# A change to a kernel

A Trainium2 kernel in Tile. Each change is traced through the code before it is run; then its result is given, and at the end why.

## The reference

~~~python
import numpy as np
import jax
import jax.numpy as jnp
def _softmax(x, axis=-1):
    return jax.nn.softmax(x, axis=axis)
def _gelu(x):
    return jax.nn.gelu(x, approximate=True)
def _silu(x):
    return jax.nn.silu(x)
def _sigmoid(x):
    return jax.nn.sigmoid(x)
def _layernorm(x, axis=-1, eps=1e-05):
    m = jnp.mean(x, axis=axis, keepdims=True)
    v = jnp.var(x, axis=axis, keepdims=True)
    return (x - m) / jnp.sqrt(v + eps)
def _scatter_add(tgt, idx, src, axis=0):
    return tgt.at[idx].add(src)
def _segment_sum(src, seg, n):
    return jax.ops.segment_sum(src, seg, n)
kernel_name = 'mk_cond_resid_d1_seqx_r2_c37050'
def setup_inputs(seed: int=0):
    np.random.seed(seed)
    _w = jnp.asarray
    def _rec_inputs():
        import jax
        import jax.numpy as jnp
        _rk = jax.random.key(seed)
        x = 7.22e-05 + 1 * jax.random.normal(jax.random.fold_in(_rk, 1), (8, 512, 1024), jnp.float32)
        _lenS = 512 - jax.random.randint(jax.random.fold_in(_rk, 7), (8,), 0, max(1, 512 // 4) + 1, jnp.int32)
        _lenS2 = 512 - jax.random.randint(jax.random.fold_in(_rk, 8), (8,), 0, max(1, 512 // 4) + 1, jnp.int32)
        cond_2048 = jax.random.bernoulli(jax.random.fold_in(_rk, 11), 0.5063, (8, 1024)).astype(jnp.float32)
        return (x, cond_2048)
    x, cond_2048 = _rec_inputs()
    def _L0_cond_setup():
        import jax, jax.numpy as jnp
        import numpy as np
        NH = 8
        NEG = -1e+30
        key = jax.random.key(seed)
        k1, k2, k3, k4 = jax.random.split(key, 4)
        B, D, T = (4, 512, 1024)
        x = jax.random.normal(k1, (B, D, T), dtype=jnp.float32)
        mask = jax.random.randint(k2, (B, T), 0, 2).astype(jnp.float32)
        lim = float(np.sqrt(6.0 / (D + D)))
        Wq = jax.random.uniform(k3, (D, D), dtype=jnp.float32, minval=-lim, maxval=lim)
        Wo = jax.random.uniform(k4, (D, D), dtype=jnp.float32, minval=-lim, maxval=lim)
        return {'x': x, 'mask': mask, 'Wq': Wq, 'Wo': Wo}
    _L0_cond_all = _L0_cond_setup()
    _L0_cond_in = {k: v for k, v in _L0_cond_all.items() if k in ('Wq', 'Wo')}
    del _L0_cond_all
    return {'x': x, 'cond_2048': cond_2048, 'L0_cond_Wq': _L0_cond_in['Wq'], 'L0_cond_Wo': _L0_cond_in['Wo']}
def reference(x, cond_2048, L0_cond_Wq, L0_cond_Wo):
    import jax
    import jax.numpy as jnp
    def _L0_cond_ref(x, mask, Wq, Wo):
        import jax, jax.numpy as jnp
        import numpy as np
        NH = 8
        NEG = -1e+30
        B, D, T = x.shape
        dk = D // NH
        scale = 1.0 / jnp.sqrt(jnp.asarray(dk, x.dtype))
        xt = jnp.transpose(x, (0, 2, 1))
        q = xt @ Wq.T
        qh = q.reshape(B, T, NH, dk).transpose(0, 2, 1, 3)
        scores = scale * jnp.einsum('bhqd,bhkd->bhqk', qh, qh)
        cmask = mask[:, None, None, :]
        rmask = mask[:, None, :, None]
        logits = (scores * cmask + (1.0 - cmask) * NEG) * rmask
        attn = jax.nn.softmax(logits, axis=-1)
        ctx = jnp.einsum('bhqk,bhkd->bhqd', attn, qh)
        ctx = ctx.transpose(0, 2, 1, 3).reshape(B, T, D)
        out = ctx @ Wo.T
        return jnp.transpose(out, (0, 2, 1))
    x = x + _L0_cond_ref(x, cond_2048, L0_cond_Wq, L0_cond_Wo)
    return x
_drawn_inputs = setup_inputs
def setup_inputs(seed=0):
    import zlib
    import numpy as np
    out = dict(_drawn_inputs(seed))
    spreads = {}
    factors = {}
    for name, (base, spread) in spreads.items():
        noise = np.random.default_rng([zlib.crc32(name.encode()), seed]).standard_normal(out[name].shape)
        drawn = base * np.exp(spread * noise) if base else spread * noise
        out[name] = jnp.asarray(drawn.astype(out[name].dtype))
    for name, factor in factors.items():
        out[name] = (out[name] * factor).astype(out[name].dtype)
    return out
~~~

## The kernel

This version passes the check below. Parts that the changes do not touch are left out, as marked.

~~~python
import math
from collections import deque
from contextlib import ExitStack
import concourse.bass as bass
import concourse.tile as tile
from concourse import mybir
from concourse.masks import make_identity
from concourse._compat import with_exitstack
F32 = mybir.dt.float32
I32 = mybir.dt.int32
AF = mybir.ActivationFunctionType
ALU = mybir.AluOpType
AX = mybir.AxisListType
PSUM = bass.MemoryType.PSUM
DRAM = bass.MemoryType.DRAM
NH = 8
NEG = -1e30
BIG = 3.0e38
Q = 32
NK = 576
TINY = 1e-26
@with_exitstack
def attention_of_all_tokens(ctx, tc, x, mask, out, ident, wqT, woT):
    nc = tc.nc
    B, D, T = x.shape
    P = 128
    DK = D // NH
    SCALE = 1.0 / math.sqrt(DK)
    ND = D // P
    NT = T // P
    NB = 512
# ... lines 32 to 34 left out
    sb = ctx.enter_context(tc.tile_pool(name="gsb", bufs=2))
    ps = ctx.enter_context(tc.tile_pool(name="gps", bufs=2, space=PSUM))
    dr = ctx.enter_context(tc.tile_pool(name="gdr", bufs=2, space=DRAM))
    def bank(name):
        return ps.tile([P, NB], F32, tag="t", name=name, bufs=4)
    xs, cqs, ncs, npens = {}, {}, {}, {}
    def load_batch(b):
        xs[b] = []
        for c in range(ND):
            xt = sb.tile([P, T], F32, tag="x", name=f"x_{b}_{c}", bufs=ND)
            nc.sync.dma_start(xt, x[b, c * P : (c + 1) * P, :])
            xs[b].append(xt)
    def load_mask(b):
        cq = sb.tile([P, NT], F32, tag="cq", name=f"cq_{b}")
        with nc.allow_non_contiguous_dma(reason="a column of the mask"):
# ... lines 50 to 62 left out
    def prep_tasks(b, pr):
        nm = f"{b}_{pr}"
        qT = sb.tile([P, T], F32, tag="qT", name=f"qT_{nm}", bufs=1)
        def project(n):
            cols = slice(n * NB, (n + 1) * NB)
            pq = bank(f"pq_{nm}_{n}")
# ... lines 69 to 79 left out
            for h in range(2):
                rows = slice(h * DK, (h + 1) * DK)
# ... lines 82 to 85 left out
                k2 = sb.tile([P, NB], F32, tag="k2", name=f"k2_{nm}_{h}", bufs=3)
                nc.gpsimd.tensor_tensor(k2, q2[:, 0:NB], ncs[b], ALU.mult)
                q2s[b, pr, h], k2s[b, pr, h] = q2, k2
        def values():
            v = sb.tile([P, T], F32, tag="v", name=f"v_{nm}", bufs=1)
            nc.vector.transpose(
                v.rearrange("p (j b) -> p b j", j=Q), qT.rearrange("p (b j) -> p b j", j=Q)
            )
            vds[b, pr] = dr.tile([P, T], F32, tag="vd", name=f"vd_{nm}", bufs=3)
# ... lines 95 to 97 left out
    def spread(b, pr, h):
        if (b, pr) not in vds:
            return
        v4 = sb.tile([P, DK, T // Q], F32, tag="v4", name=f"v4_{b}_{pr}_{h}", bufs=2)
        for a in range(A):
            nc.sync.dma_start(
                v4[a * Q : (a + 1) * Q, :, :].rearrange("i (d j) b -> i d (j b)", d=2),
                vds[b, pr][h * DK : (h + 1) * DK, :].rearrange("(d i) n -> i d n", i=Q),
            )
        v4s[b, pr, h] = v4
    es, rs, sums, ris, tes, rbs, cTs, avs = {}, {}, {}, {}, {}, {}, {}, {}
    def scores(u):
        b, pr, h, c = u
        nm = "%d_%d_%d_%d" % u
        q2, k2 = q2s[b, pr, h], k2s[b, pr, h]
        s = ps.tile([P, T], F32, tag="s", name=f"s_{nm}")
        for r in range(2):
            at = (c * P + r * NB) % T
            nc.tensor.matmul(
                s[:, r * NB : (r + 1) * NB],
                q2[r * DK : (r + 1) * DK, at : at + P],
                k2[r * DK : (r + 1) * DK, :],
# ... lines 120 to 122 left out
        if c == 0:
            sums[b, pr, h] = sb.tile([P, NT], F32, tag="sum", name=f"sum_{nm}")
            rs[b, pr, h] = sb.tile([P, T // Q, NT, Q], F32, tag="r", name=f"r_{nm}")
        e = sb.tile([P, T], F32, tag="e", name=f"e_{nm}", bufs=3)
        least = sb.tile([P, 1], F32, tag="least", name=f"least_{nm}", bufs=4)
        nc.vector.tensor_tensor_reduce(
            e, s, npens[b], cqs[b][:, c : c + 1], BIG, ALU.add, ALU.min, least
        )
        nc.scalar.activation(
            e, e, AF.Exp, bias=least, scale=-1.0, accum_out=sums[b, pr, h][:, c : c + 1]
        )
        es[u] = e
    def turn(u):
        b, pr, h, c = u
        nc.vector.transpose(
            rs[b, pr, h][:, :, c, :], es.pop(u).rearrange("p (b j) -> p b j", j=Q)
        )
    def invert(head):
        ris[head] = sb.tile([P, NT], F32, tag="ri", name="ri_%d_%d_%d" % head)
        nc.vector.reciprocal(ris[head], sums.pop(head))
    def shares(head):
        b, pr, h = head
        nm = "%d_%d_%d" % head
        ri = ris.pop(head)
        pt = bank(f"pr_{nm}")
        nc.tensor.transpose(pt[:NT, :P], ri, ident)
        rt = sb.tile([NT, P], F32, tag="rt", name=f"rt_{nm}")
        nc.scalar.copy(rt, pt[:NT, :P])
        row = dr.tile([NT, P], F32, tag="row", name=f"row_{nm}")
        nc.sync.dma_start(row, rt)
        if h == 0:
            rbs[b, pr] = sb.tile([P, T], F32, tag="rb", name=f"rb_{nm}", bufs=1)
        nc.sync.dma_start(
            rbs[b, pr][h * DK : (h + 1) * DK, :],
            row.rearrange("t p -> (t p)").partition_broadcast(DK),
        )
    def attend(head, part):
        b, pr, h = head
        nm = "%d_%d_%d" % head
        v4, r = v4s[head], rs[head]
        if part == 0:
            avs[head] = [bank(f"av_{nm}_{a}") for a in range(A)]
        av = avs[head]
        for g in range(part * A // 2, (part + 1) * A // 2):
            for t in range(NT):
                m = t % 2
                for a in range(A):
                    nc.tensor.matmul(
                        av[a][m * DK : (m + 1) * DK, 0 : NT * Q],
                        v4[a * Q : (a + 1) * Q, :, A * t + g],
                        r[a * Q : (a + 1) * Q, A * t + g, :, :].rearrange("p c j -> p (c j)"),
                        start=(g == 0 and t < 2),
                        stop=(g == A - 1 and t >= NT - 2),
# ... lines 176 to 178 left out
        rows = slice(h * DK, (h + 1) * DK)
        if h == 0:
            tes[b, pr] = [
                sb.tile([P, NT, A, Q], F32, tag=f"te{m}", name=f"te{m}_{nm}", bufs=1)
                for m in range(2)
            ]
            cTs[b, pr] = [
                sb.tile([P, NB], F32, tag="cT", name=f"cT_{nm}_{n}", bufs=10) for n in range(NN)
            ]
        te = tes[b, pr]
        for a in range(A):
            for m in range(2):
                nc.scalar.copy(
                    te[m][rows, :, a, :],
                    av[a][m * DK : (m + 1) * DK, 0 : NT * Q].rearrange("p (c j) -> p c j", j=Q),
# ... lines 194 to 196 left out
        for n in range(NN):
            cols = slice(n * NB, (n + 1) * NB)
            nc.gpsimd.tensor_tensor(
                flat[0][rows, cols], flat[0][rows, cols], flat[1][rows, cols], ALU.add
            )
            nc.gpsimd.tensor_tensor(
                cTs[b, pr][n][rows, :], flat[0][rows, cols], rbs[b, pr][rows, cols], ALU.mult
            )
        if h == 1 and pr == ND - 1:
            outs.extend(lambda ec=ec, n=n: output(b, ec, n) for n in range(NN) for ec in range(ND))
    def output(b, ec, n):
        nm = f"{b}_{ec}_{n}"
        cols = slice(n * NB, (n + 1) * NB)
        xr = sb.tile([P, NB], F32, tag="xr", name=f"xr_{nm}")
        nc.sync.dma_start(xr, x[b, ec * P : (ec + 1) * P, cols])
        po = bank(f"po_{nm}")
        for dc in range(ND):
            nc.tensor.matmul(
                po,
                woT[:, dc, ec * P : (ec + 1) * P],
                cTs[b, dc][n],
                start=(dc == 0),
                stop=(dc == ND - 1),
            )
        o = sb.tile([P, NB], F32, tag="o", name=f"o_{nm}")
        nc.scalar.copy(o, po)
        nc.gpsimd.tensor_tensor(o, o, xr, ALU.add)
        nc.gpsimd.dma_start(out[b, ec * P : (ec + 1) * P, cols], o)
    order = [(b, pr) for b in range(B) for pr in range(ND)]
    heads = [(b, pr, h) for b, pr in order for h in range(2)]
    preps, outs = deque(), deque()
    with tc.manual_schedule():
        load_batch(0)
# ... lines 230 to 232 left out
        for h in range(2):
            spread(*order[0], h)
        last = None
        for i in range(len(heads) + 1):
            head = heads[i] if i < len(heads) else None
            before = heads[i - 1] if i else None
            if head:
# ... lines 240 to 244 left out
                elif pr == ND - 2 and b + 1 < B:
                    load_batch(b + 1)
                    load_mask(b + 1)
            for s in range(NT // 2):
                for c in (2 * s, 2 * s + 1):
                    if head:
                        scores((*head, c))
                    if last:
                        turn(last)
                        if last[3] == NT - 1:
                            invert(last[:3])
                    last = (*head, c) if head else None
                if s in (1, 2) and before:
                    attend(before, s - 1)
                    if s == 2 and order.index(before[:2]) + 1 < len(order):
                        spread(*order[order.index(before[:2]) + 1], before[2])
                if s in (0, 3):
                    if preps:
                        preps.popleft()()
                    if outs and not (head and head[2] == 0):
                        outs.popleft()()
                if s == 0 and before:
# ... lines 267 to 274 stand in the diff
    DK = D // NH
    SCALE = 1.0 / math.sqrt(DK)
    ND = D // P
    NT = T // P
    NB = 512
    NN = T // NB
    G = NB // P
    A = P // Q
    KH = NK // 2
    sizes = [min(P, NK - c * P) for c in range(-(-NK // P))]
    NC = len(sizes)
    LAST = NC - 1
    assert sizes[LAST] == DK == P // 2
    W = NC * P
    sb = ctx.enter_context(tc.tile_pool(name="fsb", bufs=2))
    ps = ctx.enter_context(tc.tile_pool(name="fps", bufs=2, space=PSUM))
# ... lines 291 to 326 stand in the diff
            for d in range(ND):
                t = sb.tile([P, NB], F32, tag="x", name=f"x_{b}_{d}_{r}", bufs=NN * ND)
                nc.sync.dma_start(t, x[b, d * P : (d + 1) * P, r * NB : (r + 1) * NB])
                xs[b][d, r] = t
    def queries_of(b):
        valid = sb.tile([P, NK], F32, tag="valid", name=f"valid_{b}")
        nc.gpsimd.tensor_scalar(valid, count, kept[:, b : b + 1], None, ALU.is_lt)
        part = sb.tile([P, KH], F32, tag="part", name=f"part_{b}")
        for r in range(2):
# ... lines 336 to 342 stand in the diff
            nc.tensor.transpose(pt[:, d * P : (d + 1) * P], xs[b][d, r][:, at : at + P], ident)
# ... lines 344 to 368 stand in the diff
            xcs[b] = sb.tile([P, ND, NK], F32, tag="xc", name=f"xc_{b}", bufs=1)
        xin = xins[b][i]
        pt = bank(f"xc_{b}_{i}")
        for d in range(ND):
            nc.tensor.transpose(
                pt[:, d * n : (d + 1) * n], xin[:n, d * P : (d + 1) * P], ident[:n, :n]
            )
        nc.scalar.copy(
            xcs[b][:, :, i * P : i * P + n], pt[:, : ND * n].rearrange("p (d n) -> p d n", d=ND)
        )
        if i == LAST:
            mean = sb.tile([P, ND], F32, tag="mean", name=f"mean_{b}")
            nc.vector.tensor_tensor(mean, xbars[b][:, :, 0], xbars[b][:, :, 1], ALU.add)
            nc.vector.tensor_scalar(xcs[b][:, :, NK - 1], mean, 1.0 / T, None, ALU.mult)
    qTs, vs, tops, biases = {}, {}, {}, {}
    def project(pair, hf):
        b, pr = pair
        nm = f"{b}_{pr}"
        if hf == 0:
            qTs[pair] = sb.tile([P, W], F32, tag="qT", name=f"qT_{nm}", bufs=4)
        qT = qTs[pair]
        cols = slice(hf * KH, (hf + 1) * KH)
        pq = bank(f"pq_{nm}_{hf}")
        for d in range(ND):
            nc.tensor.matmul(
                pq[:, :KH],
                wqT[:, d, pr * P : (pr + 1) * P],
                xcs[b][:, d, cols],
                start=(d == 0),
                stop=(d == ND - 1),
# ... lines 399 to 405 stand in the diff
        v = sb.tile([P, NC, P], F32, tag="v", name=f"v_{nm}", bufs=4)
        for at, n in ((0, LAST), (LAST, 1)):
            pt = bank(f"v_{nm}_{at}")
            for i in range(n):
                c = at + i
                nc.tensor.transpose(
                    pt[:, i * P : (i + 1) * P], qT[:, c * P : (c + 1) * P], ident
                )
            nc.vector.tensor_copy(
                v[:, at : at + n, :], pt[:, : n * P].rearrange("p (c d) -> p c d", d=P)
# ... lines 416 to 422 stand in the diff
            sq.rearrange("p c (h d) -> p (c h) d", h=2),
            axis=AX.X,
            op=ALU.add,
# ... lines 426 to 443 stand in the diff
    def scores(pair, c):
        qT, nm = qTs[pair], "%d_%d_%d" % (*pair, c)
        heads = [slice(h * DK, (h + 1) * DK) for h in range(2)]
        keys = slice(c * P, c * P + sizes[c])
        if c < LAST:
            e = sb.tile([P, 2, 2, KH], F32, tag="e", name=f"e_{nm}", bufs=6)
        else:
            e = sb.tile([P, 1, 2, KH], F32, tag="el", name=f"el_{nm}")
            s = ps.tile([P, 2, NB], F32, tag="s", name=f"s_{nm}")
        for hf in range(2):
            queries = slice(hf * KH, (hf + 1) * KH)
            to = slice(0, P)
            if c < LAST:
                s = ps.tile([P, 2, NB], F32, tag="s", name=f"s_{nm}_{hf}")
            else:
                to = slice(hf * DK, (hf + 1) * DK)
            for h in range(2):
                nc.tensor.matmul(
                    s[to, h, :KH], qT[heads[h], keys], qT[heads[h], queries], start=True, stop=True
                )
            if c < LAST or hf == 1:
                nc.scalar.activation(
                    e[:, hf if c < LAST else 0, :, :],
                    s[:, :, :KH],
                    AF.Exp,
                    bias=biases[pair][:, c : c + 1],
                    scale=SCALE,
                )
        es[pair, c] = e
    def add_up(pair, c):
        b, pr = pair
# ... lines 475 to 481 stand in the diff
                e[:, :, h, :],
                (valid if c < LAST else part).rearrange("p (f k) -> p f k", k=KH),
                1.0,
                0.0,
                ALU.mult,
                ALU.add,
                sums[pr % 2][:, h, c : c + 1],
            )
    def attend(pair):
        nm = "%d_%d" % pair
        v = vs.pop(pair)
        av = ps.tile([P, 2, NB], F32, tag="av", name=f"av_{nm}", bufs=1)
        for c in range(NC):
            e = es[pair, c]
            for hf in range(2):
                for h in range(2):
                    head = slice(h * DK, (h + 1) * DK)
                    keys = slice(0, P) if c < LAST else slice(hf * DK, (hf + 1) * DK)
                    nc.tensor.matmul(
                        av[head, hf, :KH],
                        v[keys, c, head],
                        e[keys, hf if c < LAST else 0, h, :],
                        start=(c == 0),
                        stop=(c == LAST),
                    )
        avs[pair] = av
    def invert(pair):
        b, pr = pair
        acc, ri = sums[pr % 2], ris[pr % 2]
        pt = bank(f"half_{b}_{pr}")
        nc.tensor.matmul(pt[:, 0:2], halves, acc[:, :, LAST], start=True, stop=True)
        nc.vector.tensor_copy(acc[:, :, LAST], pt[:, 0:2])
        for h in range(2):
            nc.vector.tensor_tensor(acc[:, h, :], acc[:, h, :], pads[:, b, :], ALU.add)
        nc.vector.tensor_tensor(low, low, acc, ALU.min)
        nc.vector.tensor_scalar(acc, acc, TINY, None, ALU.max)
        nc.vector.reciprocal(ri[:, : 2 * NC], acc.rearrange("p h c -> p (h c)"))
        rt = sb.tile([P, Q], F32, tag="rt", name=f"rt_{b}_{pr}")
        nc.vector.transpose(rt, ri)
        row = dr.tile([2, NC, A, Q], F32, tag="row", name=f"row_{b}_{pr}")
        for a in range(A):
            nc.sync.dma_start(
                row[:, :, a, :].rearrange("h c j -> (h c) j"), rt[a * Q : a * Q + 2 * NC, :]
            )
        rb = sb.tile([P, W], F32, tag="rb", name=f"rb_{b}_{pr}")
        for h in range(2):
            nc.sync.dma_start(
                rb[h * DK : (h + 1) * DK, :],
                row[h].rearrange("c a j -> (c a j)").partition_broadcast(DK),
            )
        rbs[pair] = rb
    def contexts(pair):
        cT = sb.tile([P, NK], F32, tag="cT", name="cT_%d_%d" % pair, bufs=ND + 3)
        av, rb = avs.pop(pair), rbs.pop(pair)
        nc.vector.tensor_tensor(
            cT.rearrange("p (f k) -> p f k", f=2),
            av[:, :, :KH],
            rb[:, :NK].rearrange("p (f k) -> p f k", f=2),
            ALU.mult,
        )
# ... lines 542 to 548 stand in the diff
            ods[b] = dr.tile([NK, D], F32, tag="od", name=f"od_{b}")
        po = bank(f"po_{b}_{i}")
        for pr in range(ND):
            nc.tensor.matmul(
                po[:n, :],
                cTs[b, pr][:, i * P : i * P + n],
                woT[:, pr, :],
                start=(pr == 0),
                stop=(pr == ND - 1),
            )
        oc = sb.tile([P, D], F32, tag="oc", name=f"oc_{b}_{i}", bufs=4)
        nc.scalar.copy(oc[:n, :], po[:n, :])
        stores[0].append(
            lambda: nc.sync.dma_start(ods[b][i * P : i * P + n, :], oc[:n, :])
        )
    def load_rest(b):
        for r in range(NN):
            for d in range(ND):
                xr = sb.tile([P, NB], F32, tag="xr", name=f"xr_{b}_{r}_{d}", bufs=NN * ND)
                nc.sync.dma_start(xr, x[b, d * P : (d + 1) * P, r * NB : (r + 1) * NB])
                xrs[b, r, d] = xr
    def fetch(b):
        for i in range(NT):
            g = sb.tile([P, D], F32, tag="g", name=f"g_{b}_{i}", bufs=NT)
            nc.gpsimd.indirect_dma_start(
                out=g,
                out_offset=None,
                in_=ods[b],
                in_offset=bass.IndirectOffsetOnAxis(ap=origin[:, b, i : i + 1], axis=0),
            )
            gs[b, i] = g
    def finish(b, r, d):
        xr = xrs.pop((b, r, d))
        pt = bank(f"o_{b}_{r}_{d}")
        for i in range(G):
            nc.tensor.transpose(
                pt[:, i * P : (i + 1) * P], gs[b, r * G + i][:, d * P : (d + 1) * P], ident
            )
        nc.vector.tensor_tensor(xr, pt, xr, ALU.add)
        stores[0].append(
            lambda: nc.sync.dma_start(out[b, d * P : (d + 1) * P, r * NB : (r + 1) * NB], xr)
        )
    def issue_stores():
        for store in stores[1]:
            store()
        stores[1] = stores[0]
        stores[0] = []
    pairs = [(b, pr) for b in range(B) for pr in range(ND)]
    def tasks_of(p):
        b, pr = pairs[p]
        front, back, end = [], [], []
        if p + 2 < len(pairs):
            ahead = pairs[p + 2]
            front = [(2.0, lambda hf=hf: project(ahead, hf)) for hf in range(2)]
            front.append((0.6, lambda: values(ahead)))
# ... lines 604 to 610 stand in the diff
            if pr < 3:
                mine = {0: (0, 1), 1: (2, 3), 2: (4,)}[pr]
                (back if pr else end).extend((3.6, lambda i=i: output(b - 1, i)) for i in mine)
            else:
                back += [(0.5, lambda r=r, d=d: finish(b - 1, r, d)) for r in range(NN) for d in range(ND)]
        return mix(front, back) + end
    def mix(front, back):
        todo, t = [], [0.0, 0.0]
        lists = [deque(front), deque(back)]
        total = [max(0.1, sum(c for c, _ in x)) for x in lists]
        while lists[0] or lists[1]:
            k = 0 if lists[0] and (not lists[1] or t[0] / total[0] <= t[1] / total[1]) else 1
            cost, task = lists[k].popleft()
# ... lines 624 to 643 stand in the diff
            before = pairs[p - 1] if p else None
            todo = tasks_of(p)
            share = sum(t for t, _ in todo) / NC
            done = 0.0
            for c in range(NC):
                scores(pair, c)
                if c:
                    add_up(pair, c - 1)
                if c == 0 and before:
                    add_up(before, LAST)
# ... lines 654 to 670 stand in the diff
                    fetch(b - 1)
                while todo and (done < share * (c + 1) - 0.3 or c == LAST):
                    cost, task = todo.pop(0)
                    task()
                    done += cost
                issue_stores()
            attend(pair)
        last = pairs[-1]
        add_up(last, LAST)
        invert(last)
        issue_stores()
        load_rest(B - 1)
        worst = sb.tile([P, 1], F32, tag="worst", name="worst")
        nc.vector.tensor_reduce(worst, low.rearrange("p h c -> p (h c)"), axis=AX.X, op=ALU.min)
        pt = bank("worst_t")
        nc.tensor.transpose(pt[:1, :P], worst, ident)
        one = sb.tile([1, 1], F32, tag="one", name="one")
        nc.vector.tensor_reduce(one, pt[:1, :P], axis=AX.X, op=ALU.min)
        nc.vector.tensor_scalar(one, one, TINY, None, ALU.is_lt)
        nc.vector.tensor_copy(flag, one)
        contexts(last)
        for i in range(NC):
            output(B - 1, i)
            issue_stores()
        issue_stores()
        issue_stores()
        fetch(B - 1)
        for r in range(NN):
            for d in range(ND):
                finish(B - 1, r, d)
# ... lines 701 to 706 stand in the diff
    tc: tile.TileContext,
    x: bass.AP,
    mask: bass.AP,
    wq: bass.AP,
    wo: bass.AP,
    out: bass.AP,
):
    nc = tc.nc
# ... lines 715 to 811 stand in the diff
_INS = ['x', 'cond_2048', 'L0_cond_Wq', 'L0_cond_Wo']
_OUTS = [((8, 512, 1024), 'float32')]
def kernel(**inputs):
    import numpy as _np
    import concourse.bacc as _bacc
    import concourse.tile as _tile
    from concourse import mybir as _mybir
    from concourse.bass_utils import run_bass_kernel_spmd as _run
    nc = _bacc.Bacc("TRN2", target_bir_lowering=False, num_devices=1)
    arrays, args = {}, []
    for name in _INS:
        a = _np.ascontiguousarray(inputs[name])
        arrays[f"in_{name}_dram"] = a
        args.append(nc.dram_tensor(f"in_{name}_dram", a.shape, _mybir.dt.from_np(a.dtype), kind="ExternalInput").ap())
    for i, (shape, dtype) in enumerate(_OUTS):
        dt = _mybir.dt.from_np(_np.dtype(dtype))
        args.append(nc.dram_tensor(f"out_{i}_dram", shape, dt, kind="ExternalOutput").ap())
# ... lines 829 to 833 left out
~~~

## The check

Each version is built for the chip and then run in the instruction-level simulator with its race detector on. The run must end, and the outputs must be finite and agree with the reference within bounds. A version can fail by a data race, a semaphore race, a deadlock, NaN or inf, wrong values, a read of memory that it has not written, or a refusal by the build. The simulator fills memory that was never written with NaN and refuses most reads of bytes that still belong to an earlier tile. Tile gives a tile its slot at its first write; tiles of one tag take their slots in the order in which the code first writes them, while other ready work may be reordered; a deadlock over slots is found when the kernel is built.

## Change 1, to the kernel above

~~~diff
--- before.py
+++ after.py
@@ -267,8 +267,7 @@
                     shares(before)
         while outs:
             outs.popleft()()
-@with_exitstack
-def attention_of_kept_tokens(ctx, tc, x, out, ident, wqT, woT, kept, place, origin, flag):
+def attention_of_kept_tokens(ctx, tc, x, mask, wq, wo, out, ident, wqT, woT, verdict, flag):
     nc = tc.nc
     B, D, T = x.shape
     P = 128
@@ -291,36 +290,20 @@
     dr = ctx.enter_context(tc.tile_pool(name="fdr", bufs=2, space=DRAM))
     keep = ctx.enter_context(tc.tile_pool(name="keep", bufs=1))
     count = keep.tile([P, NK], F32, name="count")
-    nc.gpsimd.iota(
-        count, pattern=[[1, NK]], base=0, channel_multiplier=0, allow_small_or_imprecise_dtypes=True
-    )
     key = keep.tile([P, NC], F32, name="key")
-    nc.gpsimd.iota(
-        key, pattern=[[P, NC]], base=0, channel_multiplier=1, allow_small_or_imprecise_dtypes=True
-    )
-    nc.vector.tensor_scalar(key[DK:P, LAST:NC], key[DK:P, LAST:NC], float(-DK), None, ALU.add)
+    kept = keep.tile([P, B], F32, name="kept")
+    origin = keep.tile([P, B, NT], I32, name="origin")
     pads = keep.tile([P, B, NC], F32, name="pads")
-    for b in range(B):
-        nc.vector.tensor_scalar(pads[:, b, :], key, kept[:, b : b + 1], None, ALU.is_ge)
     pens = keep.tile([P, B, NC], F32, name="pens")
-    nc.vector.tensor_scalar(pens, pads, NEG, None, ALU.mult)
     halves = keep.tile([P, P], F32, name="halves")
-    for r in range(2):
-        rows = slice(r * DK, (r + 1) * DK)
-        for k in range(2):
-            nc.vector.tensor_copy(halves[rows, k * DK : (k + 1) * DK], ident[rows, rows])
-    nscale = keep.tile([1, P], F32, name="nscale")
-    nc.vector.memset(nscale, -SCALE)
     low = keep.tile([P, 2, NC], F32, name="low")
-    nc.vector.memset(low, 1.0)
-    sums, ris = [], []
-    for i in range(2):
-        sums.append(keep.tile([P, 2, NC], F32, name=f"sums_{i}"))
-        ris.append(keep.tile([P, Q], F32, name=f"ris_{i}"))
-        nc.gpsimd.memset(ris[i], 1.0)
+    sums = [keep.tile([P, 2, NC], F32, name=f"sums_{i}") for i in range(2)]
+    ris = [keep.tile([P, Q], F32, name=f"ris_{i}") for i in range(2)]
+    ranks = dr.tile([B * NT, P], F32, name="ranks", bufs=1)
     def bank(name):
         return ps.tile([P, NB], F32, tag="t", name=name)
-    xs, xbars, xds, xins, xcs, valids = {}, {}, {}, {}, {}, {}
+    xs, xbars, xds, xins, xcs, valids, searches = {}, {}, {}, {}, {}, {}, {}
+    stores = [[], []]
     def load_batch(b):
         xs[b] = {}
         for r in range(NN):
@@ -336,7 +319,7 @@
             rows = slice(r * DK, (r + 1) * DK)
             nc.gpsimd.tensor_copy(part[rows, :], valid[rows, r * KH : (r + 1) * KH])
         valids[b] = valid, part
-    def sort(b, i):
+    def turn(b, i):
         r, at = divmod(i * P, NB)
         pt = bank(f"xt_{b}_{i}")
         for d in range(ND):
@@ -344,25 +327,42 @@
         if i == 0:
             xds[b] = dr.tile([T, D], F32, tag="xd", name=f"xd_{b}")
             xbars[b] = sb.tile([P, ND, NN], F32, tag="xbar", name=f"xbar_{b}")
-        xt = sb.tile([P, D], F32, tag="xt", name=f"xt_{b}_{i}", bufs=4)
+        xt = sb.tile([P, D], F32, tag="xt", name=f"xt_{b}_{i}", bufs=5)
         nc.scalar.copy(xt, pt)
-        nc.gpsimd.indirect_dma_start(
-            out=xds[b],
-            out_offset=bass.IndirectOffsetOnAxis(ap=place[:, b, i : i + 1], axis=0),
-            in_=xt,
-            in_offset=None,
-        )
+        stores[0].append(lambda: nc.sync.dma_start(xds[b][i * P : (i + 1) * P, :], xt))
         if i % G == G - 1:
             for d in range(ND):
                 nc.vector.tensor_reduce(
                     xbars[b][:, d, r : r + 1], xs[b][d, r], axis=AX.X, op=ALU.add
                 )
-    def load_rows(b):
-        xins[b] = []
-        for i, n in enumerate(sizes):
-            xin = sb.tile([P, D], F32, tag="xin", name=f"xin_{b}_{i}", bufs=NC)
-            nc.sync.dma_start(xin[:n, :], xds[b][i * P : i * P + n, :])
-            xins[b].append(xin)
+    def load_ranks(b):
+        rank = sb.tile([P, T], F32, tag="rank", name=f"rank_{b}", bufs=1)
+        nc.sync.dma_start(
+            rank, ranks[b * NT : (b + 1) * NT, :].rearrange("c p -> (c p)").partition_broadcast(P)
+        )
+        found = sb.tile([P, NC], F32, tag="found", name=f"found_{b}")
+        source = sb.tile([P, NC], I32, tag="source", name=f"source_{b}")
+        searches[b] = rank, found, source
+    def search(b, i):
+        rank, found, source = searches[b]
+        junk = sb.tile([P, T], F32, tag="junk", name=f"junk_{b}_{i}", bufs=1)
+        col = slice(i, i + 1)
+        nc.vector.tensor_scalar(
+            junk, rank, key[:, col], 0.0, ALU.is_le, ALU.add, accum_out=found[:, col]
+        )
+        nc.vector.tensor_scalar(source[:, col], found[:, col], float(T - 1), None, ALU.min)
+    def gather(b, i):
+        n = sizes[i]
+        if i == 0:
+            xins[b] = []
+        xin = sb.tile([P, D], F32, tag="xin", name=f"xin_{b}_{i}", bufs=NC)
+        nc.gpsimd.indirect_dma_start(
+            out=xin[:n, :],
+            out_offset=None,
+            in_=xds[b],
+            in_offset=bass.IndirectOffsetOnAxis(ap=searches[b][2][:n, i : i + 1], axis=0),
+        )
+        xins[b].append(xin)
     def collect(b, i):
         n = sizes[i]
         if i == 0:
@@ -399,7 +399,7 @@
             )
         nc.scalar.copy(qT[:, cols], pq[:, :KH])
         if hf == 1:
-            nc.gpsimd.tensor_copy(qT[:, NK:W], qT[:, NK - DK : NK])
+            nc.scalar.copy(qT[:, NK:W], pq[:, KH - DK : KH])
     def values(pair):
         nm = "%d_%d" % pair
         qT = qTs[pair]
@@ -416,7 +416,7 @@
             )
         vs[pair] = v
         sq = sb.tile([P, NC, P], F32, tag="sq", name=f"sq_{nm}", bufs=1)
-        nc.gpsimd.tensor_tensor(sq, v, v, ALU.mult)
+        nc.vector.tensor_tensor(sq, v, v, ALU.mult)
         lengths = sb.tile([P, 2 * NC], F32, tag="len", name=f"len_{nm}")
         nc.vector.tensor_reduce(
             lengths,
@@ -426,18 +426,15 @@
         )
         tops[pair] = sb.tile([P, 1], F32, tag="top", name=f"top_{nm}")
         nc.vector.tensor_reduce(tops[pair], lengths, axis=AX.X, op=ALU.max)
-    def longest(pair):
-        nm = "%d_%d" % pair
-        pt = bank(f"top_{nm}")
-        nc.tensor.transpose(pt[:1, :P], tops[pair], ident)
-        tops[pair] = sb.tile([1, 1], F32, tag="top1", name=f"top1_{nm}")
-        nc.vector.tensor_reduce(tops[pair], pt[:1, :P], axis=AX.X, op=ALU.max)
     def bias_of(pair):
         b, pr = pair
-        pt = bank(f"bias_{b}_{pr}")
-        nc.tensor.matmul(pt[:, 0:1], nscale, tops.pop(pair), start=True, stop=True)
+        pt = bank(f"top_{b}_{pr}")
+        nc.tensor.matmul(
+            pt[:, :P], tops.pop(pair).to_broadcast([P, P]), ident, start=True, stop=True
+        )
         m = sb.tile([P, 1], F32, tag="m", name=f"m_{b}_{pr}")
-        nc.vector.tensor_copy(m, pt[:, 0:1])
+        nc.vector.tensor_reduce(m, pt[:, :P], axis=AX.X, op=ALU.max)
+        nc.vector.tensor_scalar(m, m, -SCALE, None, ALU.mult)
         biases[pair] = sb.tile([P, NC], F32, tag="bias", name=f"bias_{b}_{pr}")
         nc.vector.tensor_scalar(biases[pair], pens[:, b, :], m, None, ALU.add)
     es, avs, rbs, cTs = {}, {}, {}, {}
@@ -475,7 +472,7 @@
         valid, part = valids[b]
         e = es[pair, c]
         for h in range(2):
-            junk = sb.tile([P, NK], F32, tag="junk", name=f"junk_{b}_{pr}_{c}_{h}", bufs=1)
+            junk = sb.tile([P, T], F32, tag="junk", name=f"junk_{b}_{pr}_{c}_{h}", bufs=1)
             n = NK if c < LAST else KH
             nc.vector.tensor_tensor_reduce(
                 junk[:, :n].rearrange("p (f k) -> p f k", k=KH),
@@ -542,7 +539,6 @@
         nc.vector.tensor_copy(cT[:, NK - 1 : NK], qTs.pop(pair)[:, NK - 1 : NK])
         cTs[pair] = cT
     ods, gs, xrs = {}, {}, {}
-    stores = [[], []]
     def output(b, i):
         n = sizes[i]
         if i == 0:
@@ -604,7 +600,7 @@
         if b + 1 < B:
             if pr < 2:
                 mine = range(0, 5) if pr == 0 else range(5, NT)
-                back += [(0.5, lambda i=i: sort(b + 1, i)) for i in mine]
+                back += [(0.5, lambda i=i: turn(b + 1, i)) for i in mine]
             if pr == 2:
                 front = [(0.5, lambda i=i: collect(b + 1, i)) for i in range(NC)] + front
         if b > 0:
@@ -624,20 +620,120 @@
             t[k] += cost
             todo.append((cost, task))
         return todo
-    with tc.manual_schedule():
+    def turn_weights(w, wT, nm):
+        for d in range(ND):
+            pt = bank(f"{nm}_t{d}")
+            for e in range(ND):
+                nc.tensor.transpose(
+                    pt[:, e * P : (e + 1) * P], w[e][:, d * P : (d + 1) * P], ident
+                )
+            nc.scalar.copy(wT[:, d, :], pt)
+    def early():
+        BC = B * NT
+        mrow = keep.tile([BC, P], F32, name="mrow")
+        nc.sync.dma_start(mrow, mask.rearrange("b (c p) -> (b c) p", p=P))
         load_batch(0)
+        ws = []
+        for w, nm in ((wq, "wq"), (wo, "wo")):
+            ws.append([])
+            for e in range(ND):
+                t = sb.tile([P, D], F32, tag="g", name=f"{nm}_{e}", bufs=NT)
+                nc.sync.dma_start(t, w[e * P : (e + 1) * P, :])
+                ws[-1].append(t)
+        make_identity(nc, ident)
+        ones = keep.tile([P, P], F32, name="ones")
+        nc.gpsimd.memset(ones, 1.0)
+        upto = keep.tile([P, P], F32, name="upto")
+        before = keep.tile([BC, B, NT], F32, name="before")
+        same = keep.tile([BC, B], F32, name="same")
+        def where(t, src, pattern, op, base, mult):
+            nc.gpsimd.affine_select(
+                t, src, pattern=pattern, compare_op=op, fill=0.0, base=base, channel_multiplier=mult
+            )
+        where(upto, ones, [[1, P]], ALU.is_ge, 0, -1)
+        where(same, ones[:BC, :B], [[-NT, B]], ALU.is_ge, 0, 1)
+        where(same, same, [[NT, B]], ALU.is_ge, NT - 1, -1)
+        nc.gpsimd.tensor_copy(before, same.unsqueeze(2).to_broadcast([BC, B, NT]))
+        where(before, before, [[NT, B], [1, NT]], ALU.is_gt, 0, -1)
+        nc.gpsimd.iota(
+            key, pattern=[[P, NC]], base=0, channel_multiplier=1, allow_small_or_imprecise_dtypes=True
+        )
+        nc.gpsimd.iota(
+            count,
+            pattern=[[1, NK]],
+            base=0,
+            channel_multiplier=0,
+            allow_small_or_imprecise_dtypes=True,
+        )
+        for ri in ris:
+            nc.gpsimd.memset(ri, 1.0)
+        totals = keep.tile([BC, 2], F32, name="totals")
+        spread = keep.tile([BC, 2, P], F32, name="spread")
+        odd = keep.tile([BC, P], F32, name="odd")
+        nc.vector.tensor_reduce(totals[:, 0:1], mrow, axis=AX.X, op=ALU.add)
+        nc.vector.tensor_tensor(odd, mrow, mrow, ALU.mult)
+        nc.vector.tensor_tensor(odd, odd, mrow, ALU.not_equal)
+        nc.vector.tensor_reduce(totals[:, 1:2], odd, axis=AX.X, op=ALU.add)
+        nc.vector.tensor_copy(spread, totals.unsqueeze(2).to_broadcast([BC, 2, P]))
+        pt = bank("mcol_t")
+        nc.tensor.transpose(pt[:, :BC], mrow, ident[:BC, :BC])
+        mcol = keep.tile([P, BC], F32, name="mcol")
+        nc.scalar.copy(mcol, pt[:, :BC])
+        pr = bank("rank_t")
+        nc.tensor.matmul(pr[:BC, :P], mcol, upto, start=True, stop=False)
+        nc.tensor.matmul(
+            pr[:BC, :P], before.rearrange("p b c -> p (b c)"), spread[:, 0, :], start=False, stop=True
+        )
+        pk = bank("kept_t")
+        nc.tensor.matmul(pk[:, 0:B], spread[:, 0, :], same, start=True, stop=True)
+        nc.tensor.matmul(pk[:, B : B + 1], spread[:, 1, :], ones[:BC, 0:1], start=True, stop=True)
+        rank = keep.tile([BC, P], F32, name="rank_row")
+        nc.scalar.copy(rank, pr[:BC, :P])
+        nc.sync.dma_start(ranks, rank)
+        load_ranks(0)
+        nc.vector.tensor_scalar(key[DK:P, LAST:NC], key[DK:P, LAST:NC], float(-DK), None, ALU.add)
+        nc.vector.tensor_copy(kept, pk[:, 0:B])
+        most = keep.tile([P, 2], F32, name="most")
+        nc.vector.tensor_scalar(most[:, 1:2], pk[:, B : B + 1], float(T), None, ALU.mult)
+        nc.vector.tensor_reduce(most[:, 0:1], kept, axis=AX.X, op=ALU.max)
+        nc.vector.tensor_tensor(most[:, 0:1], most[:, 0:1], most[:, 1:2], ALU.add)
+        nc.vector.tensor_scalar(verdict, most[:, 0:1], float(2 * T), None, ALU.min)
+        home = keep.tile([BC, P], F32, name="home")
+        nc.vector.tensor_scalar(home, rank, float(-NK), None, ALU.add)
+        nc.vector.tensor_tensor(home, home, mrow, ALU.mult)
+        nc.vector.tensor_scalar(home, home, float(NK - 1), None, ALU.add)
+        nc.vector.memset(low, 1.0)
+        nc.vector.memset(flag, 1)
+        for r in range(2):
+            rows = slice(r * DK, (r + 1) * DK)
+            for k in range(2):
+                nc.vector.tensor_copy(halves[rows, k * DK : (k + 1) * DK], ident[rows, rows])
+        for b in range(B):
+            nc.vector.tensor_scalar(pads[:, b, :], key, kept[:, b : b + 1], None, ALU.is_ge)
+        nc.vector.tensor_scalar(pens, pads, NEG, None, ALU.mult)
+        for i in range(NT):
+            turn(0, i)
+            issue_stores()
+        issue_stores()
+        for i in range(NC):
+            search(0, i)
+        pt = bank("home_t")
+        nc.tensor.transpose(pt[:, :BC], home, ident[:BC, :BC])
+        nc.vector.tensor_copy(origin, pt[:, :BC].rearrange("p (b c) -> p b c", c=NT))
+        turn_weights(ws[0], wqT, "wq")
+        turn_weights(ws[1], woT, "wo")
+    def late():
+        for i in range(NC):
+            gather(0, i)
         queries_of(0)
-        for i in range(NT):
-            sort(0, i)
-        load_rows(0)
         load_batch(1)
+        load_ranks(1)
         for i in range(NC):
             collect(0, i)
         for pair in pairs[:2]:
             for hf in range(2):
                 project(pair, hf)
             values(pair)
-            longest(pair)
             bias_of(pair)
         for p, pair in enumerate(pairs):
             b, pr = pair
@@ -654,17 +750,19 @@
                     invert(before)
                 if c == 2 and before:
                     contexts(before)
-                if 0 < p < len(pairs) - 1:
-                    if c == 0:
-                        longest(pairs[p + 1])
-                    if c == 1:
-                        bias_of(pairs[p + 1])
-                if pr == 0 and c == 1 and b + 1 < B:
-                    queries_of(b + 1)
-                if pr == 2 and c == 0 and b + 1 < B:
-                    load_rows(b + 1)
-                    if b + 2 < B:
-                        load_batch(b + 2)
+                if 0 < p < len(pairs) - 1 and c == 1:
+                    bias_of(pairs[p + 1])
+                if b + 1 < B:
+                    if pr == 0:
+                        search(b + 1, c)
+                        if c == 1:
+                            queries_of(b + 1)
+                    if pr == 1 and c == LAST:
+                        for i in range(NC):
+                            gather(b + 1, i)
+                if pr == 2 and c == 0 and b + 2 < B:
+                    load_batch(b + 2)
+                    load_ranks(b + 2)
                 if pr == 2 and c == 3 and b > 0:
                     load_rest(b - 1)
                 if pr == 3 and c == 0 and b > 0:
@@ -701,6 +799,7 @@
                 issue_stores()
         issue_stores()
         issue_stores()
+    return early, late
 @with_exitstack
 def kernel_body(
     ctx: ExitStack,
@@ -715,97 +814,22 @@
     B, D, T = x.shape
     P = 128
     ND = D // P
-    NT = T // P
-    NB = 512
     const = ctx.enter_context(tc.tile_pool(name="const", bufs=1))
     ident = const.tile([P, P], F32, name="ident")
-    make_identity(nc, ident)
     wqT = const.tile([P, ND, D], F32, name="wqT")
     woT = const.tile([P, ND, D], F32, name="woT")
-    kept = const.tile([P, B], F32, name="kept")
-    place = const.tile([P, B, NT], I32, name="place")
-    origin = const.tile([P, B, NT], I32, name="origin")
     verdict = const.tile([P, 1], I32, name="verdict")
     flag = const.tile([1, 1], I32, name="flag")
-    with tc.tile_pool(name="start", bufs=1) as sb, tc.tile_pool(
-        name="pstart", bufs=2, space=PSUM
-    ) as ps:
-        m = sb.tile([P, B, NT], F32, name="m")
-        with nc.allow_non_contiguous_dma(reason="the mask by tokens"):
-            nc.sync.dma_start(m, mask.rearrange("b (c p) -> p b c", p=P))
-        for w, wT, nm in ((wq, wqT, "wq"), (wo, woT, "wo")):
-            wn = sb.tile([P, ND, D], F32, name=f"{nm}_n")
-            nc.sync.dma_start(wn, w.rearrange("(c p) d -> p c d", p=P))
-            for d in range(ND):
-                pt = ps.tile([P, NB], F32, tag="t", name=f"{nm}_t{d}")
-                for e in range(ND):
-                    nc.tensor.transpose(
-                        pt[:, e * P : (e + 1) * P], wn[:, e, d * P : (d + 1) * P], ident
-                    )
-                nc.scalar.copy(wT[:, d, :], pt)
-        ones = sb.tile([P, P], F32, name="ones")
-        nc.gpsimd.memset(ones, 1.0)
-        earlier = sb.tile([P, P], F32, name="earlier")
-        nc.gpsimd.affine_select(
-            earlier,
-            ones,
-            pattern=[[1, P]],
-            compare_op=ALU.is_gt,
-            fill=0.0,
-            base=0,
-            channel_multiplier=-1,
-        )
-        token = sb.tile([P, NT], F32, name="token")
-        nc.gpsimd.iota(
-            token,
-            pattern=[[P, NT]],
-            base=0,
-            channel_multiplier=1,
-            allow_small_or_imprecise_dtypes=True,
-        )
-        cols = m.rearrange("p b c -> p (b c)")
-        odd = sb.tile([P, B * NT], F32, name="odd")
-        nc.vector.tensor_tensor(odd, cols, cols, ALU.mult)
-        nc.vector.tensor_tensor(odd, odd, cols, ALU.not_equal)
-        counts = ps.tile([P, 3, B, NT], F32, tag="n", name="counts", bufs=1)
-        for i, (left, right) in enumerate(((earlier, cols), (ones, cols), (ones, odd))):
-            nc.tensor.matmul(
-                counts[:, i, :, :].rearrange("p b c -> p (b c)"), left, right, start=True, stop=True
-            )
-        pos = sb.tile([P, B, NT], F32, name="pos")
-        nc.vector.tensor_copy(pos, counts[:, 0, :, :])
-        nc.vector.memset(kept, 0.0)
-        for c in range(NT):
-            nc.vector.tensor_tensor(pos[:, :, c], pos[:, :, c], kept, ALU.add)
-            nc.vector.tensor_tensor(kept, kept, counts[:, 1, :, c], ALU.add)
-        behind = sb.tile([P, B, NT], F32, name="behind")
-        at = sb.tile([P, B, NT], F32, name="at")
-        for b in range(B):
-            nc.vector.tensor_tensor(behind[:, b, :], token, pos[:, b, :], ALU.subtract)
-            nc.vector.tensor_scalar(
-                behind[:, b, :], behind[:, b, :], kept[:, b : b + 1], None, ALU.add
-            )
-        nc.vector.tensor_tensor(at, pos, behind, ALU.subtract)
-        nc.vector.tensor_tensor(at, at, m, ALU.mult)
-        nc.vector.tensor_tensor(at, at, behind, ALU.add)
-        nc.vector.tensor_copy(place, at)
-        nc.vector.tensor_scalar(at, pos, float(1 - NK), None, ALU.add)
-        nc.vector.tensor_tensor(at, at, m, ALU.mult)
-        nc.vector.tensor_scalar(at, at, float(NK - 1), None, ALU.add)
-        nc.vector.tensor_copy(origin, at)
-        most = sb.tile([P, 2], F32, name="most")
-        nc.vector.tensor_reduce(most[:, 0:1], kept, axis=AX.X, op=ALU.max)
-        nc.vector.tensor_reduce(
-            most[:, 1:2], counts[:, 2, :, :].rearrange("p b c -> p (b c)"), axis=AX.X, op=ALU.add
-        )
-        nc.vector.tensor_scalar(most[:, 1:2], most[:, 1:2], float(T), None, ALU.mult)
-        nc.vector.tensor_tensor(most[:, 0:1], most[:, 0:1], most[:, 1:2], ALU.add)
-        nc.vector.tensor_scalar(most[:, 0:1], most[:, 0:1], float(2 * T), None, ALU.min)
-        nc.vector.tensor_copy(verdict, most[:, 0:1])
-    nc.vector.memset(flag, 1)
-    choice = nc.values_load(verdict[0:1, 0:1], min_val=0, max_val=2 * T)
-    with tc.If(choice < NK):
-        attention_of_kept_tokens(tc, x, out, ident, wqT, woT, kept, place, origin, flag)
+    with ExitStack() as pools:
+        early, late = attention_of_kept_tokens(
+            pools, tc, x, mask, wq, wo, out, ident, wqT, woT, verdict, flag
+        )
+        with tc.manual_schedule():
+            early()
+        fit = nc.values_load(verdict[0:1, 0:1], min_val=0, max_val=2 * T)
+        with tc.If(fit < NK):
+            with tc.manual_schedule():
+                late()
     again = nc.values_load(flag[0:1, 0:1], min_val=0, max_val=1)
     with tc.If(again > 0):
         attention_of_all_tokens(tc, x, mask, out, ident, wqT, woT)
~~~

### Trace

1. The diff, hunk by hunk.
 - The signature becomes a builder that returns `early, late`. It takes mask, weights and `verdict`; `place` is gone.
 - Setup: `kept`, `origin`, `pads`, `sums`, `ris` become `keep` tiles filled in `early`. A DRAM tile `ranks` [64,128] is new, and `stores` moves up.
 - `sort` becomes `turn`: tag "xt" goes from 4 to 5 bufs, and an indirect scatter becomes a deferred store in `stores[0]`.
 - `load_rows` becomes `load_ranks`, `search` and `gather` (tags "rank", "found", "source", "junk", "xin").
 - `project` and `values` move a copy and a product off GpSimd. `longest` folds into `bias_of`.
 - "junk" widens to [P, T].
 - `tasks_of` calls `turn`.
 - `early` and `late` are written out. In the pair loop `gather(b + 1, i)` stands at `pr == 1 and c == LAST`.
 - `kernel_body` runs `early()`, then `late()` under `tc.If`.

2. Rank arithmetic. `where(upto, ones, [[1, P]], ALU.is_ge, 0, -1)` keeps j - p >= 0, so the first matmul gives an inclusive count inside a chunk. `same[q,b]` is 1 for 8b <= q <= 8b+7. `before` further needs 8b + c - q > 0, so the second matmul adds earlier chunks of the same batch. A kept first token has rank 1. `search` counts ranks <= key: for key 0 that is the index of the first kept token; for key >= kept it is 1024, clipped to 1023. `home = (rank - NK)*m + NK - 1` gives rank - 1 if kept, else 575. These values are right.

3. Do the two `start=True` matmuls into `pk` spoil each other? The second clears written bits of the bank, not data (the Trainium skill, PSUM page), and no later accumulation goes to columns 0:8. `pk[:, 0:B]` survives. The `pr` pair uses start then stop over the same region. Closed.

4. New operands. `nc.scalar.copy(qT[:, NK:W], pq[:, KH - DK : KH])` reads PSUM columns 224:288 on ScalarE, which are tokens 512:576, the same as `qT[:, NK - DK : NK]`. `bias_of` multiplies a broadcast of `tops` by `ident`, so out[i,j] = top[j], and the max over j is taken on VectorE from PSUM. No GpSimd instruction newly touches PSUM. `sq` on VectorE has both inputs from one tile. Closed.

5. "t" banks in `early`: mcol_t, rank_t, kept_t on two slots. mcol_t is read before kept_t is written, and rank_t is read before the next bank is written. `kept` and `verdict` read kept_t before the turns need its slot. Closed. "g" holds eight weight tiles on eight slots; `turn_weights` reads all of them before any `fetch`.

6. Deferred stores for batch 0. `issue_stores` emits `stores[1]`, then moves `stores[0]` there, so a store goes out at the second call after its `turn`. Trip i=0: store 0 queued, nothing issued. i=1: store 0 issued. i=7: store 6 issued. The extra call issues store 7. All of `xds[0]` is written in `early`, before `gather(0, i)` in `late`. The lambdas close over locals of one `turn` call, so `i` and `xt` are not rebound. Closed.

7. Deferred stores for batch 1, in the pair loop. Is every row of `xds[1]` stored before `gather(1, i)`? The gather is emitted at p=1, c=4, ahead of `while todo` and ahead of that trip's `issue_stores()`. A turn at trip c is stored at the end of trip c+1, so all turns must be done by c=2.

8. Task list for p=1 (b=0, pr=1). `front` = 2.0, 2.0, 0.6, total 4.6. `back` = `turn(1,5)`, `turn(1,6)`, `turn(1,7)` at 0.5 each, total 1.5; the `b > 0` outputs are absent. `mix` by hand:
 - 0 <= 0: project half 0, t0/total = 0.435.
 - 0.435 > 0: turn 5, 0.333. 0.435 > 0.333: turn 6, 0.667.
 - 0.435 <= 0.667: project half 1, 0.870.
 - 0.870 > 0.667: turn 7, then values.
 The order is P0, turn 5, turn 6, P1, turn 7, values. The sum is 6.1 and `share` = 1.22.

9. Running `done < share * (c + 1) - 0.3`:
 - c=0, limit 0.92: P0, done 2.0.
 - c=1, limit 2.14: turn 5, done 2.5.
 - c=2, limit 3.36: turn 6, done 3.0; P1, done 5.0.
 - c=3, limit 4.58: nothing. This trip's `issue_stores` sends turn 6's store.
 - c=4: first `gather(1, 0..4)`, then turn 7 and values.
 So `turn(1, 7)` is emitted after all five gathers, and its store goes out only at the end of pr=2, c=0. Rows 896..1023 of `xds[1]` have no writer earlier in the program than the gathers.

10. Could a dependency move the store ahead? The gather reads `in_=xds[b]` and the store is traced later, so tracking can only make the store wait for the read (WAR). Could old contents cover it? `xds[0]` and `xds[1]` are separate DRAM tiles, and there is no earlier store of those rows.

11. Are those rows addressed? `search(1, c)` ran in p=0. About half of 1024 tokens are kept, about 519, so the last kept ranks lie in tokens 896..1023, and keys at or above kept clip to 1023, which is in the unwritten block. The gather reads unwritten rows whatever the timing. They would pass to `collect`, whose identity transposes would carry NaN into `xcs[1]`.

12. Batches b >= 1. `back` gains two outputs of 3.6, share 2.66. The order begins P0, turns 5, 6, 7, output: c=0 (limit 2.36) takes P0 and turn 5; c=1 (limit 5.02) takes turns 6 and 7. Stores leave by the end of c=2, so only batch 1 is hit.

13. "xt" slots: with five bufs, pending stores belong to at most two trips, and at p=0 the five turns spread over trips, so no slot waits on a later store. "rank" at one buf: `load_ranks(b + 2)` at pr=2 follows the last `search(b + 1, 4)` at pr=0. Neither closes a cycle.

14. Weighing: the arithmetic, banks and slots hold on the printed lines. The certain fault is the gather for batch 1 ahead of the last turn's store. It is program order, not a race, since the accesses are tracked. The forecast is a read of DRAM rows never written, met first at p=1, c=4; NaN in batch 1 would be its visible consequence.

Verdict before the run: it reads memory that it has not written, or goes out of bounds (chance of passing: 4 in 100).

### Result

The version produced NaN or inf.

~~~text
NonfiniteError: xd_1_548 has 24576 nan elements, 37.5% of the runs that the gather moves
~~~

## Trying a fix

Step 9 found it. In `xd_1_548`, D = 512, so 24576 elements are 48 rows, 37.5% of one 128-row gather: indices in the block that `turn(1, 7)` fills too late. Gathering after the loop and one more `issue_stores()` puts that store first.

~~~diff
--- before.py
+++ after.py
@@ -758,7 +758,4 @@
                         if c == 1:
                             queries_of(b + 1)
-                    if pr == 1 and c == LAST:
-                        for i in range(NC):
-                            gather(b + 1, i)
                 if pr == 2 and c == 0 and b + 2 < B:
                     load_batch(b + 2)
@@ -773,4 +770,8 @@
                     done += cost
                 issue_stores()
+            if pr == 1 and b + 1 < B:
+                issue_stores()
+                for i in range(NC):
+                    gather(b + 1, i)
             attend(pair)
         last = pairs[-1]
~~~

At `c == LAST` the task list is emptied, the loop's call moves the last turn's store to `stores[1]`, and the added call issues it. Every row then has an earlier writer, and the gathers wait for it as tracked reads. They still precede the first `collect` of the next pair. Slot counts stay as they were; the added call only lets the last turn's store leave sooner, after its producer. The remaining risk is a later fault hidden by this stop. Chance of passing: 88 in 100.

The patched version passed the check.

The pass confirms that batch 1 is read after its last turn's store and that nothing hidden behind the stop fails in this run; the patched version was not run on a chip. The patch cures the fault. The gathers now come after the pair's remaining tasks for every batch, although step 12 shows that the old place was already in order for later ones.

## Why change 1 failed

The deciding rule comes from the code and the order in which it is traced: a store issued after a read cannot feed it. Tracking can only hold such a store back until the read is done. Before the change `sort` issued its scatter at once and `load_rows` stood at pr=2, c=0, so all writers came first. A chip (not run) would be harmed, since the code makes it gather stale DRAM rows.

The trace in hindsight. Steps 7 to 9 decided it: the two-call delay in `issue_stores` and the hand-run of `mix` put turn 7's store after the gathers, and the recount agrees. Step 12 recounts too: with share 2.66, turn 7 runs at c=1.

Step 1 is false in saying "`pads`, `sums`, `ris` become `keep` tiles filled in `early`": these three were `keep` tiles before, and `sums` is not filled in `early`, but by `add_up` in `late`.

The result bears out steps 10 and 11: unwritten rows were addressed and held NaN. The check stopped at the gather's source, so the passage through `collect` was not shown.

To carry over. When a store is queued for later or its reader is moved earlier, run the task list by hand for each batch whose list differs, and confirm that every store of bytes that the read needs is emitted before the read.
